# A change to a kernel

A Trainium2 kernel in raw Bass. Each change is traced through the code before it is run; then its result is given, and at the end why.

## The inputs

From the reference program:

~~~python
kernel_name = 'mk_seq_preln_d2_jaxref_r8_e9e58f'
~~~

The reference program's inputs, by name, type and shape:

~~~text
L0_attn_x: float32 [16, 256, 128]
L0_attn_Wq: float32 [128, 128]
L0_attn_bq: float32 [128]
L0_attn_Wk: float32 [128, 128]
L0_attn_bk: float32 [128]
L0_attn_Wv: float32 [128, 128]
L0_attn_bv: float32 [128]
L0_attn_Wg: float32 [128, 128]
L0_attn_bg: float32 [128]
L0_attn_Wo: float32 [128, 128]
L0_attn_bo: float32 [128]
L0_attn_gamma: float32 [128]
L0_attn_beta: float32 [128]
L0_ffn_gate_w: float32 [128, 64]
L0_ffn_gate_b: float32 [64]
L0_ffn_w1: float32 [64, 128, 512]
L0_ffn_b1: float32 [64, 512]
L0_ffn_w2: float32 [64, 512, 128]
L0_ffn_b2: float32 [64, 128]
L1_attn_W_kv_down: float32 [128, 128]
L1_attn_W_k_up: float32 [128, 128]
L1_attn_W_v_up: float32 [128, 128]
L1_attn_W_q: float32 [128, 128]
L1_attn_W_q_rope: float32 [128, 32]
L1_attn_W_k_rope: float32 [128, 32]
L1_attn_W_o: float32 [128, 128]
L1_ffn_Wr: float32 [8, 128]
L1_ffn_W1: float32 [8, 512, 128]
L1_ffn_W2: float32 [8, 128, 256]
~~~

## The kernel

This version passes the check below. Parts that the changes do not touch are left out, as marked.

~~~python
from contextlib import ExitStack
import numpy as np
import concourse.bass as bass
from concourse import mybir
ALU = mybir.AluOpType
ACT = mybir.ActivationFunctionType
AX = mybir.AxisListType
F32 = mybir.dt.float32
BF16 = mybir.dt.bfloat16
U32 = mybir.dt.uint32
U8 = mybir.dt.uint8
P = 128
B, T = 16, 256
NTOK = B * T
NT = NTOK // P
GT = 4
GN = GT * P
NG = NT // GT
GB = GN // T
# ... lines 20 to 29 left out
NH, HD, DR = 16, 8, 32
SCORE_SCALE = float(1.0 / np.sqrt(HD + DR))
ND = NH // 2
RD = 4
KR = 3 * DR
# ... lines 35 to 38 left out
E1, K1, F1 = 8, 2, 256
# ... lines 40 to 51 left out
class Chain:
    def __init__(self, eng, sem, group, n, base=0, first=0):
        self.eng, self.sem, self.base, self.n, self.k = eng, sem, group * n + base, n, first
    def __call__(self, ins):
        self.k += 1
        ins.then_inc(self.sem, 1)
        self.eng.wait_ge(self.sem, self.base + self.k)
    def end(self, last=None):
        last = self.n if last is None else last
        assert self.k == last, (self.k, last)
def after(g, n):
    return not isinstance(g, int) or g >= n
def within(g, n):
    return not isinstance(g, int) or g < n
# ... lines 66 to 87 left out
def build(nc, x, first_w, first_b, w1, b1t, w2, b2, second_w, W1t, W2t, out, const, masks, rope):
    with ExitStack() as ctx:
        def sb(name, shape, dt=F32):
            return ctx.enter_context(nc.sbuf_tensor("sb_" + name, shape, dt))
        def sem(name):
            return ctx.enter_context(nc.semaphore(name))
# ... lines 94 to 98 left out
        pairbank = [ctx.enter_context(nc.psum_tensor(f"banks{i}", [P, 1024], F32)) for i in range(2)]
        bank = [pairbank[i // 2][:, i % 2 * 512:(i % 2 + 1) * 512] for i in range(4)]
        bank += [ctx.enter_context(nc.psum_tensor(f"bank{i}", [P, 512], F32)) for i in range(4, 8)]
        X = sb("X", [P, NT, P])
# ... lines 103 to 106 left out
        ident = cst[:, 0:128]
        iota_e = cst[:, 256:320]
        mask_sb = sb("mask_sb", [P, NL, GT, P // 2], U8)
        tri = sb("tri", [P, P], BF16)
        ones = sb("ones", [P, P], BF16)
# ... lines 112 to 131 left out
        def eb(name, shape, dt=F32):
            return early.enter_context(nc.sbuf_tensor("sb_" + name, shape, dt))
# ... lines 134 to 156 left out
        r0 = eb("r0", [P, GT, K0])
# ... lines 158 to 167 left out
        gT = eb("gT", [P, 2, HC, P])
        b1T = eb("b1T", [P, E0, HC])
# ... lines 170 to 180 stand in the diff
        maskk = sb("maskk", [P, 2, P], BF16)
        gates = sb("gates", [P, NT, K0])
        gsum = sb("gsum", [P, NT])
        gidx = sb("gidx", [P, 2, GT, K0], U32)
# ... lines 185 to 205 stand in the diff
        xgT = sb("xgT", [P, GN])
        lg1 = sb("lg1", [P, GT, E1])
        best1 = sb("best1", [P, GT, 8])
        ix1 = sb("ix1", [P, GT, 8], U32)
        ixa = sb("ixa", [P, NT, K1])
# ... lines 211 to 221 stand in the diff
        ntile = sb("ntile", [P, E1])
        tend = sb("tend", [P, E1])
# ... lines 224 to 261 left out
        s_w2c, s_pre = sem("s_w2c"), sem("s_pre")
        s_gexp, s_gsub = sem("s_gexp"), sem("s_gsub")
        s_gat = [sem("s_gat0"), sem("s_gat1")]
# ... lines 265 to 274 stand in the diff
        s_shift = [sem(f"s_shift{i}") for i in range(RD)]
# ... lines 276 to 282 stand in the diff
        s_sg, s_ac, s_acTp, s_acT, s_ydp, s_yd = (sem(n) for n in "s_sg s_ac s_acTp s_acT s_ydp s_yd".split())
# ... lines 284 to 288 left out
        def stands_alone(eng):
            eng.sem_inc(s_step, 1)
# ... lines 291 to 293 left out
        def _(sp):
            sp.dma_start(X[:, 0:GT, :], x[0:GN, :].rearrange("(t p) d -> p t d", p=P)).then_inc(s_x, 16)
            for dst, src in ((cst[:], const[:, :]), (wa[:], first_w[:, :]), (ba[:], first_b.partition_broadcast(P)),
                             (mask_in[:], masks.rearrange("p (l n) -> p l n", l=NL))):
                sp.dma_start(dst, src).then_inc(s_const, 16)
            sp.dma_start(X[:, GT:NT, :], x[GN:NTOK, :].rearrange("(t p) d -> p t d", p=P)).then_inc(s_xmore, 16)
# ... lines 300 to 305 left out
            for a in range(8):
                sp.dma_start(z1[4 * a:4 * a + 4].rearrange("a p n -> p a n"), zrow[:].unsqueeze(1).broadcast_to([P, 4, 8 * PX])).then_inc(s_zero1, 16)
# ... lines 308 to 311 left out
            def weights(pair, i):
                e = pair * 2
                sp.dma_start(w1r[:, 2 * i:2 * i + 2, :], w1[bass.ds(e, 2)].rearrange("e d h -> d e h")).then_inc(s_w[i], 16)
                sp.dma_start(w2r[:, 2 * i:2 * i + 2].rearrange("p e c d -> p (e c) d"),
                             w2[bass.ds(e, 2)].rearrange("e (c p) d -> p (e c) d", p=P)).then_inc(s_w[i], 16)
            def slots(pair, q):
                sp.dma_start(xs[:, q, :], slots_in[bass.ds(pair * P, P), :]).then_inc(s_xs[q], 16)
            def store(pair, q):
                sp.wait_ge(s_ys, pair + 1)
                sp.dma_start(slots_out[bass.ds(pair * P, P), :], ys[:, q, :]).then_inc(s_yo[q], 16)
# ... lines 322 to 324 left out
            for p in range(2):
                sp.wait_ge(s_scat[p], 16 * GT * K0 * (NG // 2))
# ... lines 327 to 345 left out
            for dst, src in ((wc[:], second_w[:, :]), (rope_sb[:], rope[:, :])):
                sp.dma_start(dst, src).then_inc(s_w2c, 16)
            sp.wait_ge(s_pre, 1)
            for r in range(2):
                sp.dma_start(SK[KM + r:KM + r + 1].bitcast(F32), onerow[:]).then_inc(s_ones1, 16)
            sp.wait_ge(s_xa, 1)
            sp.dma_start(w1d[:], W1t.rearrange("p (e n) -> p e n", e=E1)).then_inc(s_wd, 16)
            sp.dma_start(w2d[:], W2t.rearrange("p (e c n) -> p e c n", e=E1, c=2)).then_inc(s_wd, 16)
            def write_parts(grp, side):
                g, p = grp.g, grp.par
                sp.wait_ge((s_ql, s_kl)[side], g + 1)
                for r, src in enumerate(((qkh, qkh, qkl), (qkh, qkl, qkh))[side]):
                    sp.dma_start(parts[p, side, r * HD:(r + 1) * HD].rearrange("d h n -> (d h) n"),
                                 src[:, side].bitcast(F32)).then_inc(s_parts, 16)
            def fill(grp, i):
# ... lines 361 to 373 stand in the diff
                sp.wait_ge(s_mT, g * ND + i + 1)
                for h in range(2):
                    sp.dma_start(SQ[KM + h:KM + h + 1, 2 * r:2 * r + 2, :].bitcast(F32), mT[8 * h:8 * h + 8, i % 2, :]
# ... lines 377 to 386 left out
            for p in range(2):
                sp.wait_ge(s_scat1[p], 16 * GT * K1 * (NG // 2))
            sp.wait_ge(s_zero1, 16 * 8)
            sp.wait_ge(s_tiles, 1)
            def tile_in(t, q):
                row = sp.value_load(tli[0:1, 1, bass.ds(t, 1)], min_val=0, max_val=E1 * REG - P)
                sp.dma_start(xd[:, q, :], rows1_in[bass.ds(row, P), :]).then_inc(s_xs[q], 16)
# ... lines 394 to 415 left out
            def result(g):
                sp.wait_ge(s_fin, g + 1)
                sp.dma_start(out_t[:, bass.ds(g * GT, GT), :], X[:, bass.ds(g * GT, GT), :]).then_inc(s_out, 16)
# ... lines 419 to 426 left out
            sp.wait_ge(s_out, 16 * NG)
        @block.gpsimd
        def _(pool):
# ... lines 430 to 435 left out
            def residuals(grp):
# ... lines 437 to 440 left out
                pool.tensor_tensor(xb[:, grp.par], xn[:, grp.par], bo_b.unsqueeze(1).broadcast_to([P, GT, P]),
                                   ALU.add).then_inc(s_xnb, 1)
                xt = X[:, bass.ds(g * GT, GT), :]
                pool.tensor_tensor(xt, xt, beta_b.unsqueeze(1).broadcast_to([P, GT, P]), ALU.add).then_inc(s_xnb, 1)
# ... lines 445 to 458 left out
            def gather0(grp):
                if after(grp.g, 2):
                    pool.wait_ge(s_radd, grp.g - 1)
                pool.tensor_copy(gidx[:, grp.par, :, 0:K0], gslot[:, bass.ds(grp.g * GT, GT), :]).then_inc(s_gidx, 1)
# ... lines 463 to 474 left out
            def scatter1(grp):
                g, p = grp.g, grp.par
                pool.wait_ge(s_row1, g + 1)
                for k in range(K1):
                    if k:
                        pool.wait_ge(s_scat1[p], 16 * GT * (K1 * grp.half + k))
                    stands_alone(pool)
                    pool.tensor_copy(xg[:, p, :, P], places[:, k, bass.ds(g * GT, GT)]).then_inc(s_place, 1)
                    pool.wait_ge(s_place, K1 * g + k + 1)
# ... lines 484 to 501 left out
        def _(act):
            act.wait_ge(s_const, 16 * NCONST)
            def norm_in(grp):
                act.wait_ge(s_xnTp, grp.g + 1)
                act.activation(xnT[:], bank[0][:], ACT.Copy).then_inc(s_xnT, 1)
# ... lines 507 to 515 left out
            def cross(grp):
                act.wait_ge(s_cross, grp.g + 1)
                act.activation(AXT[:], bank[4][:, 0:GB * P].rearrange("p (b n) -> p b n", b=GB), ACT.Copy).then_inc(s_axt, 1)
            def attended(grp):
                act.wait_ge(s_av, grp.g + 1)
                act.activation(OT[:], bank[5][:], ACT.Copy).then_inc(s_ot, 1)
            def router_in0(grp):
                act.wait_ge(s_xfTp, grp.g + 1)
                act.activation(xfT[:], bank[7][:], ACT.Copy).then_inc(s_xfT, 1)
# ... lines 525 to 530 left out
            with act.Fori(1, NPAIR // 2) as j:
                for p in range(2):
# ... lines 533 to 544 stand in the diff
                act.wait_ge((s_q1p, s_kp)[side], grp.g + 1)
                act.activation(qkh[:, side], bank[2][:], ACT.Copy).then_inc((s_qh, s_kh)[side], 1)
            def values_in(grp):
                act.wait_ge(s_v1p, grp.g + 1)
                act.activation(V1[:, grp.par, :, :, 0:HD], bank[2][:].rearrange("p (t h d) -> p t h d", t=GT, h=NH), ACT.Copy).then_inc(s_v1, 1)
            def shift_rows(grp, i):
                act.wait_ge(s_mTp, grp.g * ND + i + 1)
                if after(grp.g, 1) or i >= 2:
                    r = (i - 2) % RD
                    act.wait_ge(s_shift[r], 64 * grp.g + (32 * (1 + (i - 2) // RD) if i >= 2 else 0))
                act.activation(mT[:, i % 2, :], bank[7][0:16, 0:P], ACT.Copy).then_inc(s_mT, 1)
# ... lines 556 to 558 left out
            def raw_out(grp, i):
                act.wait_ge(s_pv, grp.g * (ND // 2) + i // 2 + 1)
                act.activation(raw[:], bank[6][:], ACT.Copy).then_inc(s_raw, 1)
            def attended_in(grp):
                act.wait_ge(s_attTp, grp.g + 1)
                act.activation(attT[:], bank[3][:], ACT.Copy).then_inc(s_attT, 1)
            def router_in(grp):
                act.wait_ge(s_xgTp, grp.g + 1)
                act.activation(xgT[:], bank[3][:], ACT.Copy).then_inc(s_xgT, 1)
            def some(i, lo, hi):
                def stage(grp):
                    for n in range(lo, hi):
                        exponentials(grp, i, n)
# ... lines 572 to 579 stand in the diff
                slots_of += [some(i, 0, 2)]
                if i % 2 == 0:
                    slots_of.append(((lambda k: lambda grp: raw_out(grp, k))((i - 1) % ND), 2 if i else 3))
                slots_of += [(shifts(k), lag), some(i, 2, 4)] + more.get(i, [])
# ... lines 584 to 586 left out
            def d_in(t, p):
                act.wait_ge(s_xsTp, NPAIR + t + 1)
                act.activation(xdT[:, p], bank[p][:, 0:P], ACT.Copy).then_inc(s_xsT, 1)
# ... lines 590 to 592 left out
            def d_out(t, p, q, wait):
# ... lines 594 to 596 left out
                act.activation(yd[:, q], bank[6 + p][:, 0:P], ACT.Copy).then_inc(s_yd, 1)
# ... lines 598 to 615 left out
        def _(dve):
# ... lines 617 to 625 left out
            dve.memset(ones[:], 1.0).then_inc(s_tri, 1)
            dve.wait_ge(s_tri, 2)
            def variance(i, link, src):
# ... lines 629 to 636 left out
                dve.tensor_scalar(ve[:, i, :], mv[:, i, :, 1], EPS, None, ALU.add).then_inc(s_ve[i], 1)
# ... lines 638 to 652 left out
            def norm(grp):
# ... lines 654 to 657 left out
                normalize(0, grp, X[:, bass.ds(g * GT, GT), :], xn[:, p]).then_inc(s_xn, 1)
            def values(grp):
# ... lines 660 to 663 left out
                dve.tensor_tensor(V[:, p], bank[3][:].rearrange("p (t n) -> p t n", t=GT),
                                  bv_b.unsqueeze(1).broadcast_to([P, GT, P]), ALU.add).then_inc(s_ve_, 1)
            def diagonal(grp):
# ... lines 667 to 670 left out
                dve.tensor_tensor(q, q, gg, ALU.mult).then_inc(s_upd, 1)
                if after(g, 2):
                    dve.wait_ge(s_av, g - 1)
                dve.tensor_tensor(AD[:, p].rearrange("p (t n) -> p t n", t=GT), bank[6][:].rearrange("p (t n) -> p t n", t=GT),
                                  ident.unsqueeze(1).broadcast_to([P, GT, P]), ALU.mult).then_inc(s_aev, 1)
                dve.wait_ge(s_aev, g * NLP + 1)
            def level(grp, lo, hi):
# ... lines 678 to 680 left out
                for lv in range(lo, hi):
# ... lines 682 to 684 left out
                    if m < 64:
# ... lines 686 to 688 left out
                        dve.tensor_tensor(blocks(k, m)[:, :, 0], blocks(k, m)[:, :, 0],
                                          t3[:, :, 1:2].broadcast_to([P, GN // m // 2, m]), ALU.mult).then_inc(s_upd, 1)
# ... lines 691 to 723 left out
            def post_c(grp):
# ... lines 725 to 727 left out
                normalize(2, grp, X[:, bass.ds(g * GT, GT), :], xf[:, p]).then_inc(s_xf, 1)
# ... lines 729 to 754 left out
            def place(grp):
# ... lines 756 to 762 left out
                dve.sem_inc(s_posr, 1)
# ... lines 764 to 772 left out
                dve.sem_inc(s_slot, 1)
# ... lines 774 to 784 left out
            def turn(pair, i):
                p = i % 2
                dve.wait_ge(s_hTp, pair + 1)
                dve.tensor_tensor(hT[:, p].rearrange("p c (e s) -> p c e s", e=2),
                                  bank[3 + p][:].rearrange("p (c e s) -> p c e s", c=HC, e=2),
                                  b1T[:, bass.ds(2 * pair, 2), :].rearrange("p e c -> p c e").unsqueeze(3).broadcast_to([P, HC, 2, CAP]),
                                  ALU.add).then_inc(s_hT, 1)
            def outputs(pair, i, lap):
# ... lines 793 to 796 left out
                dve.tensor_tensor(ys[:, q], bank[5 + i % 2][:, 0:P],
                                  b2_b[:, bass.ds(pair, 1)].rearrange("p o d -> p (o d)"), ALU.add).then_inc(s_ys, 1)
# ... lines 799 to 821 left out
            dve.memset(ones8[:], 1.0)
# ... lines 823 to 830 stand in the diff
                last = dve.tensor_scalar(maskk[:, h], Y[:, 0], -MASKED, MASKED, ALU.mult, ALU.add)
            link(last)
            link(dve.memset(V1[:, :, :, :, HD:HD + 1], 1.0))
            dve.sem_inc(s_pre, 1)
            link(dve.tensor_tensor(gates[:], top0[:], top0[:, :, 0:1].broadcast_to([P, NT, K0]), ALU.subtract))
            dve.sem_inc(s_gsub, 1)
            dve.wait_ge(s_gexp, 1)
            link(dve.tensor_reduce(gsum[:], gates[:], AX.X, ALU.add))
            link(dve.reciprocal(gsum[:], gsum[:]))
            link(dve.tensor_tensor(gates[:], gates[:], gsum[:].unsqueeze(2).broadcast_to([P, NT, K0]), ALU.mult))
# ... lines 841 to 846 stand in the diff
                dve.wait_ge(s_gat[p], 16 * GT * K0 * (grp.half + 1))
                for k in range(lo, hi):
                    for t in range(GT):
                        xt = X[:, bass.ds(g * GT + t, 1), :].rearrange("p o d -> p (o d)")
# ... lines 851 to 853 left out
                if hi == K0:
                    dve.sem_inc(s_radd, 1)
                link.end(hi)
            def combined_stats(grp):
                link = Chain(dve, c_C, grp.g, 5, first=3)
                variance(3, link, X[:, bass.ds(grp.g * GT, GT), :])
                link.end()
            def combined_norm(grp):
# ... lines 862 to 890 stand in the diff
            def maxima(grp, i, h):
# ... lines 892 to 922 stand in the diff
                link = Chain(dve, c_R, g, 3)
                dve.wait_ge(s_wo1, g + 1)
                xt = X[:, bass.ds(g * GT, GT), :]
                link(dve.tensor_tensor(xt, xt, bank[3][:].rearrange("p (t n) -> p t n", t=GT), ALU.add))
                dve.sem_inc(s_x3, 1)
                variance(4, link, xt)
                link.end()
            def output_norm(grp):
                g, p = grp.g, grp.par
                if after(g, 2):
                    dve.wait_ge(s_scat1[p], 16 * GT * K1 * grp.half)
# ... lines 934 to 940 stand in the diff
                for t in range(GT):
                    last = dve.max(best1[:, t, :], lg1[:, t, :])
                link(last)
                dve.tensor_copy(gt1[:, bass.ds(g * GT, GT), :], best1[:, :, 0:K1])
                for t in range(GT):
                    last = dve.max_index(ix1[:, t, :], best1[:, t, :], lg1[:, t, :])
# ... lines 947 to 969 stand in the diff
                link(dve.scalar_tensor_tensor(srow1[:, p], ixg, float(REG), posg, ALU.mult, ALU.add))
                dve.sem_inc(s_row1, 1)
                link.end()
# ... lines 973 to 976 left out
            def side(stage, which):
# ... lines 978 to 986 stand in the diff
                k, lag = next_duo(i, 2)
# ... lines 988 to 994 left out
            dve.sem_inc(s_gsub, 1)
            dve.wait_ge(s_tot, 1)
# ... lines 997 to 1010 left out
            dve.sem_inc(s_tiles, 1)
# ... lines 1012 to 1015 left out
            dve.sem_inc(s_tiles, 1)
            link.end()
            def d_act(t, p):
                dve.wait_ge(s_sg, t + 1)
                dve.tensor_tensor(ac[:, p], bank[2 + p][:, 0:F1], sg[:, p], ALU.mult).then_inc(s_ac, 1)
# ... lines 1021 to 1060 left out
        def _(pe):
# ... lines 1062 to 1141 left out
            def earlier0(grp):
# ... lines 1143 to 1146 left out
                for t in range(GT):
                    dst = bank[7][:, 256 + t * E0:256 + (t + 1) * E0]
# ... lines 1149 to 1158 left out
            def tokens_in(pair, i, lap):
                p, q = i % 2, i % NQ
                pe.wait_ge(s_xs[q], 16 * (lap * (PAIRS // NQ) + i // NQ + 1))
                pe.transpose(bank[7 * p][:, 0:P], xs[:, q, :], ident).then_inc(s_xsTp, 1)
# ... lines 1163 to 1204 left out
                pairs(lap)
            pairs(NROUND - 1, last_lap=True)
# ... lines 1207 to 1212 stand in the diff
                if after(g, 1):
                    pe.wait_ge(s_v1, g)
# ... lines 1215 to 1246 stand in the diff
                    bk = bank[b]
                    keys = SK[0:KM, 2 * r + h, :].rearrange("p (b c n) -> p b c n", b=GB, c=2)[:, b, ::-1, :]
# ... lines 1249 to 1253 left out
                                     skip_group_check=True)
                last.then_inc(s_max, 1)
# ... lines 1256 to 1262 stand in the diff
                    pe.wait_ge(s_norm, 2 * turned_pairs(g, i))
                pe.transpose(bank[7][0:16, 0:P], ms[:, i % 2, :].bitcast(F32), ident).then_inc(s_mTp, 1)
            def scores(grp, i, n):
                g, r = grp.g, i % RD
# ... lines 1267 to 1270 left out
                if n == 0:
                    pe.wait_ge(s_shift[r], 64 * g + (32 if i < RD else 64))
# ... lines 1273 to 1279 left out
            def values(grp, i):
                g, p = grp.g, grp.par
                pe.wait_ge(s_exp, (g * ND + i + 1) * 4)
                if i == 0:
                    pe.wait_ge(s_v1, g + 1)
# ... lines 1285 to 1297 left out
            def turn_values(grp, m):
# ... lines 1299 to 1301 left out
                pe.wait_ge(s_mT, g * ND + (2 * m + 4 if m < 3 or within(g, NG - 1) else ND))
# ... lines 1303 to 1309 stand in the diff
                pe.wait_ge(s_norm, 2 * (g + 1) * (ND // 2))
                if after(g, 1):
                    pe.wait_ge(s_row1, g)
                for t in range(GT):
                    last = pe.transpose(bank[3][:, t * P:(t + 1) * P], att[:, t, :], ident)
                last.then_inc(s_attTp, 1)
# ... lines 1316 to 1327 stand in the diff
            def logits1(grp):
                pe.wait_ge(s_xgT, grp.g + 1)
                for t in range(GT):
                    last = pe.matmul(bank[3][:, t * E1:(t + 1) * E1], xgT[:, t * P:(t + 1) * P], wr_sb[:], start=True, stop=True)
                last.then_inc(s_lg1, 1)
            def earlier1(grp):
                g = grp.g
# ... lines 1335 to 1347 stand in the diff
                        scores(grp, i, n)
                return stage, 2
# ... lines 1350 to 1356 stand in the diff
                slots_of += [some_scores(i, 0, 2), ((lambda k: lambda grp: values(grp, k))((i - 1) % ND), 2 if i else 3),
                             on(i, 1, turn_maxima), on(i, 2, max_scores, 0), some_scores(i, 2, 4)]
                if i % 2 == 0:
                    slots_of.append(((lambda m: lambda grp: turn_values(grp, m))((i // 2 - 1) % (ND // 2)), 2 if i else 3))
# ... lines 1361 to 1367 stand in the diff
                p = q % 2
                pe.wait_ge(s_xs[q], 16 * (NPAIR // NQ + lap + 1))
                pe.transpose(bank[p][:, 0:P], xd[:, q, 0:P], ident).then_inc(s_xsTp, 1)
# ... lines 1371 to 1411 left out
def constants():
# ... lines 1413 to 1421 left out
    for level, m in enumerate(LEVELS):
        j = np.arange(P)[:, None]
        i = np.array([i for i in range(P) if i // m % 2 == 1])[None]
        masks[:, level] = (j // m % 2 == 0) & (i // m == j // m + 1)
# ... lines 1426 to 1432 stand in the diff
        return w.reshape(P, NH, HD).transpose(0, 2, 1).reshape(P, NH * HD)
    def swapped(w):
        return np.concatenate([w[:, DR // 2:], w[:, :DR // 2]], 1)
# ... lines 1436 to 1438 left out
    out["first_b"] = np.concatenate([a["L0_attn_" + n] for n in ("bv", "bo", "gamma", "beta")] + [a["L0_ffn_gate_b"]])
    for n in ("w1", "w2", "b2"):
# ... lines 1441 to 1448 stand in the diff
    return {n: np.ascontiguousarray(v) for n, v in out.items()}
# ... lines 1450 to 1459 left out
~~~

## The check

Each version is built for the chip and then run in the instruction-level simulator with its race detector on. The run must end, and the outputs must be finite and agree with the reference within bounds. A version can fail by a data race, a semaphore race, a deadlock, NaN or inf, wrong values, a read of memory that it has not written, or a refusal by the build. The simulator fills memory that was never written with NaN and refuses most reads of bytes that still belong to an earlier tile. The race detector takes semaphore waits and drains, with what follows from them, as order. Queue order serves between TensorE's matmuls and transposes, except in the row-tile case below; on another engine it does not order a compute instruction's write after an earlier compute instruction's read, whatever the distance. It also counts as data races, when nothing orders them, two engines on one PSUM bank and 32-partition quadrant, reads included; two matmuls from different row tiles of one tiling mode into one bank and quadrant; and two Pool instructions in which different Q7 cores both read or both write the same 16 partitions, the cores being counted from each operand's start partition. A wait on an engine's compute instruction covers its earlier compute instructions. Most reads of SBUF or PSUM bytes last written under another tensor's name are refused, padding included.

## Change 1, to the kernel above

~~~diff
--- before.py
+++ after.py
@@ -170,11 +170,15 @@
         b2_b = eb("b2_b", [P, NPAIR, P])
         ys = eb("ys", [P, NQ, P])
         early.close()
-        wc = sb("wc", [P, 5 * P + 4 * DR + E1])
-        wkvd_sb, wku_sb, wvu_sb, wq1_sb, wo1_sb = (wc[:, i * P:(i + 1) * P] for i in range(5))
-        wqr_sb, wkr_sb = (wc[:, 5 * P + 2 * DR * i:5 * P + 2 * DR * (i + 1)] for i in range(2))
-        wr_sb = wc[:, 5 * P + 4 * DR:]
-        rope_sb = sb("rope", [2 * DR, T])
+        wc = sb("wc", [P, 6 * P + 4 * DR + E1])
+        wkvd_sb, wq1_sb, wo1_sb, half_sum = (wc[:, i * P:(i + 1) * P] for i in range(4))
+        wup_sb = wc[:, 4 * P:6 * P + 2 * DR]
+        wqr_sb = wc[:, 6 * P + 2 * DR:6 * P + 4 * DR]
+        wr_sb = wc[:, 6 * P + 4 * DR:]
+        wkvdT = sb("wkvdT", [P, P])
+        wf = sb("wf", [P, 2 * P + 4 * DR])
+        wk_sb1, wv_sb1, wrope_sb = (wf[:, i * P:(i + 1) * P] for i in range(3))
+        rope_sb = sb("rope", [P, T])
         identb = sb("identb", [P, P], BF16)
         ones8 = sb("ones8", [P, E1])
         maskq = sb("maskq", [P, 2, P], BF16)
@@ -185,21 +189,21 @@
         R = sb("R", [P, 2, GT * K0, P])
         xa = sb("xa", [P, GT, P])
         xaT = sb("xaT", [P, GN])
-        ckvT = sb("ckvT", [P, GN])
         qkh = sb("qkh", [P, 2, GN], F32R)
         qkl = sb("qkl", [P, 2, GN], F32R)
-        rt = sb("rt", [DR, 2, GN])
-        rp = sb("rp", [KR, 2, GN], F32R)
+        rt = sb("rt", [P, GN])
+        rh = sb("rh", [P, GN], F32R)
+        rl = sb("rl", [P, GN], F32R)
         SQ = sb("SQ", [P, 2 * RD, GN], F32R)
         SK = sb("SK", [P, 2 * RD, GN], F32R)
         V1 = sb("V1", [P, 2, GT, NH, 32])
-        mx = sb("mx", [P, 2, 2, GB, 2])
+        mx = sb("mx", [P, 2, 2, GB, 3])
         ms = sb("ms", [P, 2, 2 * 8], F32R)
         mT = sb("mT", [2 * 8, 2, P])
         onerow = sb("onerow", [2 * RD, GN])
         PT = sb("PT", [P, 2, 4, 384])
         raw = sb("raw", [P, GN])
-        rec = sb("rec", [P, 4, 4])
+        rec = sb("rec", [P, 2, 4, GB])
         att = sb("att", [P, GT, P])
         attT = sb("attT", [P, GN])
         xg = sb("xg", [P, 2, GT, PX])
@@ -211,11 +215,10 @@
         posa = sb("posa", [P, NT, K1])
         oh1 = sb("oh1", [P, GT, K1, E1])
         ohp1 = sb("ohp1", [P, GT, K1, E1])
-        M1 = sb("M1", [P, GT, E1])
-        M1b = sb("M1b", [P, GT, E1], BF16)
-        gcnt1 = sb("gcnt1", [P, E1])
-        count1 = sb("count1", [P, E1])
-        count1b = sb("count1b", [P, E1], BF16)
+        M1 = sb("M1", [P, E1, GT + 1])
+        M1b = sb("M1b", [P, E1, GT], BF16)
+        before1 = sb("before1", [P, E1, GT + 1], BF16)
+        within1 = sb("within1", [P, E1, GT + 1])
         srow1 = sb("srow1", [P, 2, GT, K1], U32)
         w1d = sb("w1d", [P, E1, 2 * F1])
         w2d = sb("w2d", [P, E1, 2, P])
@@ -265,10 +268,10 @@
         s_radd, s_gidx = sem("s_radd"), sem("s_gidx")
         s_ve += [sem("s_ve3"), sem("s_ve4")]
         s_rs += [sem("s_rs3"), sem("s_rs4")]
-        (s_xa, s_xaTp, s_xaT, s_ckvp, s_ckv, s_q1p, s_qh, s_ql, s_qr, s_rq, s_kp, s_kh, s_kl, s_v1p, s_v1, s_kr, s_rk,
+        (s_xa, s_xaTp, s_xaT, s_foldp, s_fold, s_q1p, s_qh, s_ql, s_ropep, s_rt, s_kp, s_kh, s_kl, s_v1p, s_v1, s_rot, s_rh, s_rl,
          s_parts, s_max, s_maxr, s_ms, s_mTp, s_mT, s_st, s_exp, s_pv, s_raw, s_rawTp, s_norm,
          s_attTp, s_attT, s_wo1, s_x3, s_xg, s_xgTp, s_xgT, s_lg1, s_M1, s_pos1, s_row1) = (
-            sem(n) for n in ("s_xa s_xaTp s_xaT s_ckvp s_ckv s_q1p s_qh s_ql s_qr s_rq s_kp s_kh s_kl s_v1p s_v1 s_kr s_rk "
+            sem(n) for n in ("s_xa s_xaTp s_xaT s_foldp s_fold s_q1p s_qh s_ql s_ropep s_rt s_kp s_kh s_kl s_v1p s_v1 s_rot s_rh s_rl "
                              "s_parts s_max s_maxr s_ms s_mTp s_mT s_st s_exp s_pv s_raw s_rawTp s_norm "
                              "s_attTp s_attT s_wo1 s_x3 s_xg s_xgTp s_xgT s_lg1 s_M1 s_pos1 s_row1").split())
         s_fill = [sem(f"s_fill{i}") for i in range(RD)]
@@ -276,7 +279,7 @@
         s_scat1 = [sem("s_scat1_0"), sem("s_scat1_1")]
         s_put = s_scat + s_scat1
         put_from = [16 * GT * K0 * (NG // 2)] * 2 + [16 * GT * K1 * (NG // 2)] * 2
-        c_C, c_N, c_R, c_T, c_Q = (sem(n) for n in ("c_C", "c_N", "c_R", "c_T", "c_Q"))
+        c_C, c_R, c_T, c_Q = (sem(n) for n in ("c_C", "c_R", "c_T", "c_Q"))
         s_fin1 = sem("s_fin1")
         s_tot, s_tiles = sem("s_tot"), sem("s_tiles")
         s_wd, s_xmore, s_place, s_dest = (sem(n) for n in ("s_wd", "s_xmore", "s_place", "s_dest"))
@@ -361,13 +364,15 @@
                 g, p, r = grp.g, grp.par, i % RD
                 if i == 0:
                     sp.wait_ge(s_parts, 96 * (g + 1))
-                    sp.wait_ge(s_rk, g + 1)
+                    sp.wait_ge(s_rl, g + 1)
                 if after(g, 1) or i >= RD:
                     sp.wait_ge(s_st, 4 * (g * ND + i - RD + 1))
+                if i < RD:
+                    for S, r0, n, src in ((SQ, 0, 2 * DR, rh[0:2 * DR]), (SQ, 2 * DR, DR, rl[0:DR]),
+                                          (SK, 0, DR, rl[2 * DR:3 * DR]), (SK, DR, 2 * DR, rh[2 * DR:4 * DR])):
+                        sp.dma_start(S[r0:r0 + n, 2 * r:2 * r + 2, :].bitcast(F32), src.bitcast(F32).unsqueeze(1).broadcast_to([n, 2, GN])
+                                     ).then_inc(s_fill[r], 16)
                 for side, S in ((0, SQ), (1, SK)):
-                    if i < RD:
-                        sp.dma_start(S[0:KR, 2 * r:2 * r + 2, :].bitcast(F32),
-                                     rp[:, side].bitcast(F32).unsqueeze(1).broadcast_to([KR, 2, GN])).then_inc(s_fill[r], 16)
                     sp.dma_start(S[KR:KM, 2 * r:2 * r + 2, :].bitcast(F32), parts[p, side, :, 2 * i:2 * i + 2, :]).then_inc(s_fill[r], 16)
             def shift(grp, i):
                 g, r = grp.g, i % RD
@@ -533,12 +538,20 @@
                     gelus(2 * j + p, p)
             act.wait_ge(s_gsub, 1)
             act.activation(gates[:], gates[:], ACT.Exp).then_inc(s_gexp, 1)
+            act.wait_ge(s_foldp, 1)
+            act.activation(wkvdT[:], bank[2][:, 0:P], ACT.Copy).then_inc(s_fold, 1)
+            act.wait_ge(s_foldp, 2)
+            act.activation(wf[:, 0:2 * P + 2 * DR], bank[3][:, 0:2 * P + 2 * DR], ACT.Copy).then_inc(s_fold, 1)
             def norm1_in(grp):
                 act.wait_ge(s_xaTp, grp.g + 1)
                 act.activation(xaT[:], bank[2][:], ACT.Copy).then_inc(s_xaT, 1)
-            def latent(grp):
-                act.wait_ge(s_ckvp, grp.g + 1)
-                act.activation(ckvT[:], bank[2][:], ACT.Copy).then_inc(s_ckv, 1)
+            def rope_upper(grp):
+                g = grp.g
+                if after(g, 1):
+                    for r in range(RD):
+                        act.wait_ge(s_fill[r], 128 * g - 32)
+                act.wait_ge(s_rot, g + 1)
+                act.activation(rh[:], bank[3][:], ACT.Copy).then_inc(s_rh, 1)
             def upper(grp, side):
                 if after(grp.g, 1):
                     act.wait_ge(s_parts, 96 * grp.g)
@@ -572,8 +585,8 @@
                 return stage, 2
             def shifts(i):
                 return lambda grp: shift_rows(grp, i)
-            more = {0: [(norm1_in, 1), (attended_in, 3)], 1: [(latent, 1)], 2: [(lambda grp: upper(grp, 0), 1)],
-                    3: [(lambda grp: upper(grp, 1), 1)], 4: [(values_in, 1)], 5: [(router_in, 3)]}
+            more = {0: [(norm1_in, 1), (attended_in, 3)], 1: [(lambda grp: upper(grp, 0), 1)],
+                    3: [(lambda grp: upper(grp, 1), 1), (rope_upper, 1)], 4: [(values_in, 1)], 5: [(router_in, 3)]}
             slots_of = []
             for i in range(ND):
                 k, lag = next_duo(i, 1)
@@ -823,8 +836,9 @@
             dve.tensor_copy(identb[:], ident)
             for h in range(2):
                 dve.tensor_scalar(maskq[:, h], cst[:, 128:256], MASKED, None, ALU.mult)
-            dve.memset(count1[:], 0.0)
-            dve.memset(count1b[:], 0.0)
+            dve.memset(M1[:, :, 0:1], 0.0)
+            dve.memset(within1[:, :, 0:1], 0.0)
+            dve.memset(within1[:, :, 1:GT + 1], 1.0)
             dve.memset(V1[:], 0.0)
             link(dve.tensor_tensor(Y[:, 0], cst[:, 128:256], ident, ALU.add))
             for h in range(2):
@@ -841,6 +855,7 @@
             link(dve.tensor_tensor(gates[:], gates[:], valid[:], ALU.mult))
             link.end()
             dve.wait_ge(s_w2c, 32)
+            dve.tensor_copy(wf[:, 2 * P + 2 * DR:], wqr_sb).then_inc(s_pre, 1)
             def combine(grp, lo, hi):
                 g, p = grp.g, grp.par
                 link = Chain(dve, c_C, g, 5, first=lo)
@@ -862,29 +877,13 @@
                 if after(grp.g, 1):
                     dve.wait_ge(s_xaTp, grp.g)
                 normalize(3, grp, X[:, bass.ds(grp.g * GT, GT), :], xa[:]).then_inc(s_xa, 1)
-            def rotate(grp, side):
-                g = grp.g
-                link = Chain(dve, c_N, g, 8, first=4 * side)
-                dve.wait_ge((s_qr, s_kr)[side], g + 1)
-                for h in range(2):
-                    last = dve.tensor_tensor(rt[:, h].rearrange("p (b t) -> p b t", b=GB),
-                                      bank[3][h * DR:(h + 1) * DR, :].rearrange("p (b t) -> p b t", b=GB),
-                                      rope_sb[h * DR:(h + 1) * DR, :].unsqueeze(1).broadcast_to([DR, GB, T]), ALU.mult)
-                link(last)
-            def rotated(grp, side):
-                g = grp.g
-                link = Chain(dve, c_N, g, 8, first=4 * side + 1)
-                if side == 0 and after(g, 1):
-                    for r in range(RD):
-                        dve.wait_ge(s_fill[r], 96 * g - 32)
-                link(dve.tensor_tensor(rt[:, 0], rt[:, 0], rt[:, 1], ALU.add))
-                for r in ((0, 1), (0, 2))[side]:
-                    last = dve.tensor_copy(rp[r * DR:(r + 1) * DR, side], rt[:, 0])
-                link(last)
-                r = (2, 1)[side]
-                link(dve.tensor_tensor(rp[r * DR:(r + 1) * DR, side], rt[:, 0], rp[0:DR, side].bitcast(F32), ALU.subtract))
-                dve.sem_inc((s_rq, s_rk)[side], 1)
-                link.end(4 * side + 4)
+            def rotate(grp):
+                dve.wait_ge(s_ropep, grp.g + 1)
+                dve.tensor_tensor(rt[:].rearrange("p (b t) -> p b t", b=GB), bank[3][:].rearrange("p (b t) -> p b t", b=GB),
+                                  rope_sb[:].unsqueeze(1).broadcast_to([P, GB, T]), ALU.mult).then_inc(s_rt, 1)
+            def rope_lower(grp):
+                dve.wait_ge(s_rh, grp.g + 1)
+                dve.tensor_tensor(rl[:], bank[3][:], rh[:].bitcast(F32), ALU.subtract).then_inc(s_rl, 1)
             def lower(grp, side):
                 dve.wait_ge((s_qh, s_kh)[side], grp.g + 1)
                 dve.tensor_tensor(qkl[:, side], bank[2][:], qkh[:, side].bitcast(F32), ALU.subtract).then_inc((s_ql, s_kl)[side], 1)
@@ -892,31 +891,30 @@
                 u = grp.g * ND + i
                 m = mx[:, i % 2]
                 dve.wait_ge(s_max, u * 2 + h + 1)
-                for c, lo, hi in ((0, P, 2 * P), (1, 2 * P, 4 * P)):
-                    last = dve.tensor_reduce(m[:, h, :, c], pairbank[0][:].rearrange("p (b n) -> p b n", b=GB)[:, :, lo:hi], AX.X, ALU.max)
-                last.then_inc(s_maxr, 1)
+                dve.tensor_reduce(m[:, h], pairbank[0][:].rearrange("p (b c n) -> p b c n", b=GB, c=4)[:, :, 1:4, :], AX.X, ALU.max
+                                  ).then_inc(s_maxr, 1)
                 if h == 1:
                     dve.wait_ge(s_maxr, u * 2 + 2)
-                    mm = m.rearrange("p h b c -> p (h b c)")
-                    dve.tensor_scalar(ms[:, i % 2, 0:8], mm, -1.0, None, ALU.mult).then_inc(s_ms, 1)
-                    dve.wait_ge(s_ms, 2 * u + 1)
-                    dve.scalar_tensor_tensor(ms[:, i % 2, 8:16], mm, -1.0, ms[:, i % 2, 0:8].bitcast(F32), ALU.mult, ALU.subtract).then_inc(s_ms, 1)
+                    mm = m.rearrange("p h b c -> p (h b) c")
+                    upper, lower = (ms[:, i % 2, 8 * j:8 * j + 8].rearrange("p (a c) -> p a c", c=2) for j in range(2))
+                    dve.tensor_tensor(mm[:, :, 1], mm[:, :, 1], mm[:, :, 2], ALU.max).then_inc(s_ms, 1)
+                    dve.wait_ge(s_ms, 3 * u + 1)
+                    dve.tensor_scalar(upper, mm[:, :, 0:2], -1.0, None, ALU.mult).then_inc(s_ms, 1)
+                    dve.wait_ge(s_ms, 3 * u + 2)
+                    dve.scalar_tensor_tensor(lower, mm[:, :, 0:2], -1.0, upper.bitcast(F32), ALU.mult, ALU.subtract).then_inc(s_ms, 1)
             def divide(grp, m):
                 g = grp.g
                 n = g * (ND // 2) + m
                 dve.wait_ge(s_rawTp, n + 1)
                 if m == 0 and after(g, 1):
                     dve.wait_ge(s_attTp, g)
-                v5 = bank[7][:].rearrange("p (u c h b d) -> p u c h b d", u=2, c=2, h=2, b=2)
-                dve.reciprocal(rec[:], bank[7][:].rearrange("p (u j d) -> p u j d", u=4, j=4)[:, :, :, HD]).then_inc(s_norm, 1)
+                v4 = bank[7][:].rearrange("p (c j b d) -> p c j b d", c=2, j=4, b=GB)
+                dve.reciprocal(rec[:].rearrange("p c j b -> p (c j b)"), bank[7][:].rearrange("p (a d) -> p a d", d=32)[:, :, HD]).then_inc(s_norm, 1)
                 dve.wait_ge(s_norm, 2 * n + 1)
-                r5 = rec[:].rearrange("p (u c) (h b) -> p u c h b", u=2, h=2)
                 for c in range(2):
-                    for b in range(2):
-                        h0 = 4 * m * HD
-                        last = dve.tensor_tensor(
-                            att[:, 2 * b + c, h0:h0 + 4 * HD].rearrange("p (u h d) -> p u h d", u=2, h=2),
-                            v5[:, :, c, :, b, 0:HD], r5[:, :, c, :, b].unsqueeze(3).broadcast_to([P, 2, 2, HD]), ALU.mult)
+                    last = dve.tensor_tensor(
+                        att[:, c::2, 4 * m * HD:4 * (m + 1) * HD].rearrange("p b (j d) -> p j b d", j=4),
+                        v4[:, c, :, :, 0:HD], rec[:, c].unsqueeze(3).broadcast_to([P, 4, GB, HD]), ALU.mult)
                 last.then_inc(s_norm, 1)
             def output_stats(grp):
                 g = grp.g
@@ -934,7 +932,7 @@
                 normalize(4, grp, X[:, bass.ds(g * GT, GT), :], xg[:, p, :, 0:P]).then_inc(s_xg, 1)
             def choose1(grp):
                 g, p = grp.g, grp.par
-                link = Chain(dve, c_Q, g, 11)
+                link = Chain(dve, c_Q, g, 10)
                 dve.wait_ge(s_lg1, g + 1)
                 link(dve.tensor_copy(lg1[:], bank[3][:, 0:GT * E1].rearrange("p (t e) -> p t e", t=GT)))
                 stands_alone(dve)
@@ -947,23 +945,23 @@
                 link(last)
                 ixg, posg = ixa[:, bass.ds(g * GT, GT), :], posa[:, bass.ds(g * GT, GT), :]
                 link(dve.tensor_copy(ixg, ix1[:, :, 0:K1]))
-                for t in range(GT):
-                    last = dve.tensor_tensor(oh1[:, t], iota_e[:, 0:E1].unsqueeze(1).broadcast_to([P, K1, E1]),
-                                         ixa[:, bass.ds(g * GT + t, 1), :].rearrange("p o k -> p (o k)").unsqueeze(2).broadcast_to([P, K1, E1]), ALU.is_equal)
-                link(last)
-                dve.tensor_tensor(M1b[:], oh1[:, :, 0], oh1[:, :, 1], ALU.add).then_inc(s_M1, 1)
-                link(dve.tensor_reduce(gcnt1[:], oh1[:].rearrange("p t k e -> p e (t k)"), AX.X, ALU.add))
-                link.end(6)
+                link(dve.tensor_tensor(oh1[:].rearrange("p t k e -> p (t k) e"), iota_e[:, 0:E1].unsqueeze(1).broadcast_to([P, GT * K1, E1]),
+                                       ixg.rearrange("p t k -> p (t k)").unsqueeze(2).broadcast_to([P, GT * K1, E1]), ALU.is_equal))
+                oh_e = oh1[:].rearrange("p t k e -> p k e t")
+                dve.tensor_tensor(M1b[:], oh_e[:, 0], oh_e[:, 1], ALU.add)
+                link(dve.tensor_tensor(M1[:, :, 1:GT + 1], oh_e[:, 0], oh_e[:, 1], ALU.add))
+                link(dve.tensor_tensor_scan(before1[:].rearrange("p e t -> p (e t)"), within1[:].rearrange("p e t -> p (e t)"),
+                                            M1[:].rearrange("p e t -> p (e t)"), 0.0, ALU.mult, ALU.add))
+                dve.sem_inc(s_M1, 1)
+                link.end(7)
             def place1(grp):
                 g, p = grp.g, grp.par
-                link = Chain(dve, c_Q, g, 11, first=6)
+                link = Chain(dve, c_Q, g, 10, first=7)
                 ixg, posg = ixa[:, bass.ds(g * GT, GT), :], posa[:, bass.ds(g * GT, GT), :]
                 dve.wait_ge(s_pos1, g + 1)
-                for t in range(GT):
-                    last = dve.tensor_tensor(ohp1[:, t], oh1[:, t], bank[3][:, 256 + t * E1:256 + (t + 1) * E1].unsqueeze(1).broadcast_to([P, K1, E1]), ALU.mult)
-                link(last)
-                link(dve.tensor_tensor(count1[:], count1[:], gcnt1[:], ALU.add))
-                link(dve.tensor_copy(count1b[:], count1[:]))
+                dve.tensor_copy(M1[:, :, 0], before1[:, :, GT])
+                link(dve.tensor_tensor(ohp1[:], oh1[:], bank[3][:, 256:256 + GT * E1].rearrange("p (e t) -> p t e", t=GT).unsqueeze(2)
+                                       .broadcast_to([P, GT, K1, E1]), ALU.mult))
                 link(dve.tensor_reduce(posg, ohp1[:], AX.X, ALU.add))
                 if after(g, 2):
                     dve.wait_ge(s_scat1[p], 16 * GT * K1 * grp.half)
@@ -978,9 +976,8 @@
                 return lambda grp: stage(grp, which), 1
             def choices(lo, hi):
                 return lambda grp: combine(grp, lo, hi), 0
-            before = {3: [side(rotated, 0)], 4: [side(rotated, 1)], 5: [choices(0, 1)], 6: [choices(2, 3)],
-                      7: [(combined_stats, 0)]}
-            behind = {1: [(output_stats, 3)], 2: [side(lower, 0), side(rotate, 0)], 3: [side(lower, 1), side(rotate, 1)],
+            before = {4: [(rope_lower, 1)], 5: [choices(0, 1)], 6: [choices(2, 3)], 7: [(combined_stats, 0)]}
+            behind = {1: [(output_stats, 3)], 2: [side(lower, 0), (rotate, 1)], 3: [side(lower, 1)],
                       4: [(output_norm, 3)], 5: [choices(1, 2)], 6: [(choose1, 3)], 7: [(place1, 3), (combined_norm, 0)]}
             slots_of = []
             for i in range(ND):
@@ -1207,6 +1204,11 @@
             pe.wait_ge(s_w2c, 32)
             pe.wait_ge(s_pre, 1)
             pe.wait_ge(s_ones1, 32)
+            pe.transpose(bank[2][:, 0:P], wkvd_sb, ident).then_inc(s_foldp, 1)
+            pe.wait_ge(s_fold, 1)
+            pe.matmul(bank[3][:, 0:2 * P + 2 * DR], wkvdT[:], wup_sb, start=True, stop=True).then_inc(s_foldp, 1)
+            pe.wait_ge(s_fold, 2)
+            pe.wait_ge(s_pre, 2)
             def norm1_in(grp):
                 g = grp.g
                 pe.wait_ge(s_xa, g + 1)
@@ -1215,32 +1217,30 @@
                 for t in range(GT):
                     last = pe.transpose(bank[2][:, t * P:(t + 1) * P], xa[:, t, :], ident)
                 last.then_inc(s_xaTp, 1)
-            def latent(grp):
+            def own_q(grp):
                 pe.wait_ge(s_xaT, grp.g + 1)
-                pe.matmul(bank[2][:], wkvd_sb[:], xaT[:], start=True, stop=True).then_inc(s_ckvp, 1)
-            def own_q(grp):
+                pe.matmul(bank[2][:], wq1_sb, xaT[:], start=True, stop=True).then_inc(s_q1p, 1)
+            def rope_in(grp):
                 g = grp.g
-                pe.wait_ge(s_ckv, g + 1)
-                pe.matmul(bank[2][:], wq1_sb[:], xaT[:], start=True, stop=True).then_inc(s_q1p, 1)
                 if after(g, 2):
                     pe.wait_ge(s_x3, g - 1)
-                pe.matmul(bank[3][0:2 * DR, :], wqr_sb[:], xaT[:], start=True, stop=True).then_inc(s_qr, 1)
+                pe.matmul(bank[3][:], wrope_sb, xaT[:], start=True, stop=True).then_inc(s_ropep, 1)
             def own_k(grp):
-                g = grp.g
-                pe.wait_ge(s_ql, g + 1)
-                pe.matmul(bank[2][:], wku_sb[:], ckvT[:], start=True, stop=True).then_inc(s_kp, 1)
-                pe.wait_ge(c_N, 8 * g + 1)
-                pe.matmul(bank[3][0:2 * DR, :], wkr_sb[:], ckvT[:], start=True, stop=True).then_inc(s_kr, 1)
+                pe.wait_ge(s_ql, grp.g + 1)
+                pe.matmul(bank[2][:], wk_sb1, xaT[:], start=True, stop=True).then_inc(s_kp, 1)
+            def rope_sum(grp):
+                pe.wait_ge(s_rt, grp.g + 1)
+                pe.matmul(bank[3][:], half_sum, rt[:], start=True, stop=True).then_inc(s_rot, 1)
             def own_v(grp):
                 pe.wait_ge(s_kl, grp.g + 1)
                 for t in range(GT):
-                    last = pe.matmul(bank[2][:, t * P:(t + 1) * P], ckvT[:, t * P:(t + 1) * P], wvu_sb[:], start=True, stop=True)
+                    last = pe.matmul(bank[2][:, t * P:(t + 1) * P], xaT[:, t * P:(t + 1) * P], wv_sb1, start=True, stop=True)
                 last.then_inc(s_v1p, 1)
             def max_scores(grp, i, h):
                 g, r = grp.g, i % RD
                 u = g * ND + i
                 if h == 0:
-                    pe.wait_ge(s_fill[r], 96 * g + (64 if i < RD else 96))
+                    pe.wait_ge(s_fill[r], 128 * g + (96 if i < RD else 128))
                 if h or i or after(g, 1):
                     pe.wait_ge(s_maxr, 2 * u + h)
                 for b in range(GB):
@@ -1256,7 +1256,7 @@
             def turn_maxima(grp, i):
                 g = grp.g
                 u = g * ND + i
-                pe.wait_ge(s_ms, 2 * u + 2)
+                pe.wait_ge(s_ms, 3 * u + 3)
                 if i or after(g, 1):
                     pe.wait_ge(s_mT, u)
                 if i >= 4 or after(g, 1):
@@ -1303,7 +1303,8 @@
                 if m or after(g, 1):
                     pe.wait_ge(s_norm, 2 * n)
                 for c in range(4):
-                    last = pe.transpose(bank[7][:, c * P:(c + 1) * P], raw[:, c * P:(c + 1) * P], ident)
+                    at = (c % 2 * 2 + c // 2) * P
+                    last = pe.transpose(bank[7][:, at:at + P], raw[:, c * P:(c + 1) * P], ident)
                 last.then_inc(s_rawTp, 1)
             def attended_in(grp):
                 g = grp.g
@@ -1316,12 +1317,12 @@
             def output1(grp):
                 pe.wait_ge(s_attT, grp.g + 1)
                 for t in range(GT):
-                    last = pe.matmul(bank[3][:, t * P:(t + 1) * P], attT[:, t * P:(t + 1) * P], wo1_sb[:], start=True, stop=True)
+                    last = pe.matmul(bank[3][:, t * P:(t + 1) * P], attT[:, t * P:(t + 1) * P], wo1_sb, start=True, stop=True)
                 last.then_inc(s_wo1, 1)
             def router_in(grp):
                 g, p = grp.g, grp.par
                 pe.wait_ge(s_xg, g + 1)
-                pe.wait_ge(s_rk, g + 3 if within(g, NG - 2) else NG)
+                pe.wait_ge(s_rl, g + 3 if within(g, NG - 2) else NG)
                 for t in range(GT):
                     last = pe.transpose(bank[3][:, t * P:(t + 1) * P], xg[:, p, t, 0:P], ident)
                 last.then_inc(s_xgTp, 1)
@@ -1335,13 +1336,9 @@
                 pe.wait_ge(s_M1, g + 1)
                 if after(g, 1):
                     pe.wait_ge(s_row1, g)
-                for t in range(GT):
-                    dst = bank[3][:, 256 + t * E1:256 + (t + 1) * E1]
-                    pe.matmul(dst, tri[:], M1b[:, t], start=True, stop=False)
-                    for u in range(t):
-                        pe.matmul(dst, ones[:], M1b[:, u], start=False, stop=False)
-                    last = pe.matmul(dst, ones[:], count1b[:], start=False, stop=True)
-                last.then_inc(s_pos1, 1)
+                dst = bank[3][:, 256:256 + GT * E1]
+                pe.matmul(dst, tri[:], M1b[:].rearrange("p e t -> p (e t)"), start=True, stop=False)
+                pe.matmul(dst, ones[:], before1[:, :, 0:GT], start=False, stop=True).then_inc(s_pos1, 1)
             def some_scores(i, lo, hi):
                 def stage(grp):
                     for n in range(lo, hi):
@@ -1350,7 +1347,7 @@
             def on(i, n, stage, *args):
                 k, lag = next_duo(i, n)
                 return lambda grp: stage(grp, k, *args), lag
-            more = {0: [(norm1_in, 1), (attended_in, 3)], 1: [(latent, 1), (output1, 3)], 2: [(own_q, 1)], 3: [(own_k, 1)],
+            more = {0: [(norm1_in, 1), (attended_in, 3)], 1: [(own_q, 1), (output1, 3)], 2: [(rope_in, 1)], 3: [(own_k, 1), (rope_sum, 1)],
                     4: [(own_v, 1)], 5: [(router_in, 3)], 6: [(logits1, 3)], 7: [(earlier1, 3)]}
             slots_of = []
             for i in range(ND):
@@ -1361,7 +1358,7 @@
                 slots_of += more[i] + [on(i, 2, max_scores, 1)]
             steps(pe, slots_of)
             pe.wait_ge(s_row1, NG)
-            pe.matmul(bank[0][:, 0:E1], ones[:], count1b[:], start=True, stop=True).then_inc(s_tot, 1)
+            pe.matmul(bank[0][:, 0:E1], ones[:], before1[:, :, GT], start=True, stop=True).then_inc(s_tot, 1)
             pe.wait_ge(s_wd, 32)
             pe.wait_ge(s_tiles, 1)
             def d_in(t, q, lap):
@@ -1426,7 +1423,7 @@
     inv = (1.0 / 10000.0 ** (np.arange(0, DR, 2, dtype=np.float32) / np.float32(DR))).astype(np.float32)
     angle = np.outer(np.arange(T, dtype=np.float32), inv).astype(np.float32)
     cos, sin = np.cos(angle).T, np.sin(angle).T
-    rope = np.ascontiguousarray(np.concatenate([cos, cos, -sin, sin], 0).astype(np.float32))
+    rope = np.ascontiguousarray(np.concatenate([cos, cos, -sin, sin] * 2, 0).astype(np.float32))
     return {"const": cst, "masks": masks.reshape(P, -1), "rope": rope}
 def layout(a):
     def by_dim(w):
@@ -1441,8 +1438,9 @@
         out[n] = a["L0_ffn_" + n]
     out["b1t"] = a["L0_ffn_b1"].reshape(E0, HC, P).transpose(2, 0, 1).reshape(P, E0 * HC)
     qr, kr = a["L1_attn_W_q_rope"], a["L1_attn_W_k_rope"]
-    out["second_w"] = np.concatenate([a["L1_attn_W_kv_down"], by_dim(a["L1_attn_W_k_up"]), a["L1_attn_W_v_up"],
-                                      by_dim(a["L1_attn_W_q"]), a["L1_attn_W_o"], qr, swapped(qr), kr, swapped(kr),
+    half_sum = np.kron(np.array([[0, 0, 1, 1], [0, 0, 1, 1], [1, 1, 0, 0], [1, 1, 0, 0]]), np.eye(DR)).astype(np.float32)
+    out["second_w"] = np.concatenate([a["L1_attn_W_kv_down"], by_dim(a["L1_attn_W_q"]), a["L1_attn_W_o"], half_sum,
+                                      by_dim(a["L1_attn_W_k_up"]), a["L1_attn_W_v_up"], kr, swapped(kr), qr, swapped(qr),
                                       a["L1_ffn_Wr"].T], 1)
     out["W1t"] = a["L1_ffn_W1"].transpose(2, 0, 1).reshape(P, E1 * 2 * F1)
     out["W2t"] = a["L1_ffn_W2"].reshape(E1, P, 2, F1 // 2).transpose(3, 0, 2, 1).reshape(P, E1 * F1)
~~~

### Trace

1. Hunks in order.
 - Weights: `wc` 776 to 904 columns, new `wkvdT`, `wf`, and `rope_sb` on 128 partitions.
 - Buffers: `ckvT` and `rp` go; `rh`, `rl` in; `rt`, `mx`, `rec`, `M1`, `M1b` reshaped; `before1`, `within1` replace the counters.
 - Semaphores: `s_foldp`, `s_fold`, `s_ropep`, `s_rt`, `s_rot`, `s_rh`, `s_rl` in; `s_ckvp`, `s_ckv`, `s_qr`, `s_rq`, `s_kr`, `s_rk`, `c_N` out.
 - SP: `fill` issues six DMAs for i < RD.
 - ACT: fold copies, `rope_upper`, and `upper(0)` moved to slot 1.
 - DVE: memsets, `wf` tail copy, `rotate`, `rope_lower`, `maxima`, `divide`, `choose1`, `place1`.
 - PE: fold, `rope_in`, `rope_sum`, `turn_values` positions, `earlier1`, final total.
 - Host: `rope` doubled, `second_w` reordered.

2. Weight columns. `second_w` is kv_down, q, o, half_sum (0 to 512), k_up, v_up (512 to 768), kr, swapped kr (768 to 832), qr, swapped qr (832 to 896), Wr (896 to 904). `wup_sb` is 512:832 and `wqr_sb` 832:896, which agrees. The fold is `wkvdT.T @ wup` = kv_down times [k_up v_up kr skr], 320 columns in one bank. `wrope_sb` is `wf[:,256:384]`: kr, skr, qr, sqr.

3. Rope algebra. Bank 3 rows hold kr, skr, qr, sqr in blocks of 32, and the doubled table gives cos and signed sin to each pair. Column blocks 0 and 1 of `half_sum` take rows 2 and 3, so outputs are q, q, k, k. Then SQ rows are qh, qh, ql and SK rows kl, kh, kh. The product is qh·kl + qh·kh + ql·kh, the same three terms as before in another order.

4. Are the fold's bytes written before use? PE waits `s_w2c` 32, transposes into bank 2, ACT copies, PE waits `s_fold` 1, multiplies into bank 3, ACT copies, PE waits `s_fold` 2 and `s_pre` 2. The `wf` tail is written by DVE after `dve.wait_ge(s_w2c, 32)`. The first sem_inc of `s_pre` precedes the copy's on one engine. DVE waits `s_gexp`, and ACT does Exp before `s_foldp`, so no cycle forms. Phase-one waits in the early region are left out. The new buffers are written after `s_w2c` or at the place of the old memsets.

5. Fill counts. For each r, i < 4 gives 6·16 = 96, and i + 4 gives 32, hence 128 per group. `max_scores` waits 128g + 96 or 128g + 128, matching. The second batch waits on `s_st`, whose scores follow the first fill. `rope_upper` at g = 1 waits 96, all reads of the old `rh` and `rl`. `rope_lower` waits `s_rh`, so it inherits that. The loop name `r0` is local to `fill`.

6. Bank 3 traffic. `rope_in` waits `s_x3`, g−1 for g ≥ 2. For g = 1, does anything order `rope_lower(0)` before it? PE's look-ahead `max_scores(0,0,0)` waits `s_fill[0]` ≥ 96, and that fill waits `s_rl` 1; it comes first in PE order. `rope_sum` waits `s_rt`; ACT reads after `s_rot`, DVE after `s_rh`; `router_in` waits `s_rl` g+3, which is the lag-1 group plus 1. The reads of ACT and DVE are thus ordered too.

7. Buffers between groups. `rt` is rewritten after `s_ropep` g+1, which covers PE's earlier `rope_sum(g-1)`. `rh` is rewritten after `s_rot` g+1, which follows `s_rt`, which follows `rope_lower(g-1)` on DVE. `xaT` is now read until `own_v`; the next `norm1_in` copy waits `s_xaTp`, later on PE. Bank 2: `own_q` waits `s_xaT`, `own_k` waits `s_ql`, `own_v` waits `s_kl`.

8. Deadlock? Chain for g: PE slot 2 `rope_in`, DVE behind 2 `rotate`, PE slot 3 `rope_sum`, ACT end of slot 3, DVE before 4. The fills of group g−1 for i ≤ 3 are already needed by PE's `max_scores` about slot 1. `own_k` needs `s_ql` from DVE behind 2 and `upper(0)` in ACT slot 1. No backward wait appears; the SP step list is left out.

9. `maxima`. One reduce over blocks 1 to 3 of two batches gives `[P,GB,3]`; block 2 and 3 merge into index 1. `s_ms` has three increments: waits 3u+1, 3u+2, and PE's 3u+3. The order (h b) c equals the former eight columns. Rewriting `mx[i%2]` two duos later comes after the waits of duo u+1.

10. `divide`. Chunks c = 0,1,2,3 go to positions 0,2,1,3, so bank 7 is (c, u, h, b, d) = (c, j, b, d). `att[:, c::2]` is token tile 2b+c, j = 2u+h. Three free dims, as before. `rec` is overwritten only after `s_rawTp`, for which PE waited `s_norm` 2n.

11. Routing. `within1` is 0 in column 0 and 1 elsewhere, so the scan gives before1[e,0] = carry and before1[e,t] = carry plus earlier tiles. Ones over partitions of columns 0:4 plus `tri` on `M1b` equals the former sum. Per-partition counts reach at most 32, exact in bf16. Column GT is copied to the next carry and totalled at the end. Both matmuls address 32 elements; the first has start, the second accumulates.

12. Chain counts. `choose1`: lg1, max, max_index, ixg, oh1, M1, scan = 7. `place1`: ohp1, posg, srow1 = 10. `before1` is rewritten after `s_pos1` in `place1`. The carry copy is covered by the following link's wait. `ohp1` has one PSUM input and three free dims: t step 1, k step 0, e step 4.

13. Space: +512 (wc), +512, +1536, −2048 (ckvT), −2048 (rt), small others about +200; it shrinks. Does the builder refuse a scan into bf16? The Trainium skill does not say; the engine computes in fp32 and values are small integers, and nothing printed shows a refusal.

14. Weighing. No fault was followed to a failure. The riskiest new access is the reuse of `rh` and `rl` under fill DMAs, closed by `act.wait_ge(s_fill[r], 128 * g - 32)`. The leftover doubt is the bf16 scan output and the left-out step lists. The forecast is that the version should pass.

Verdict before the run: it passes the check (chance of passing: 82 in 100).

### Result

The version passed the check. It also gave the right result on a Trainium2 chip.

## Why change 1 passed

A near version failed with a data race:

~~~text
RaceCondition: Single-core race (core 0)
WRITE(sb_wkvdT) without proper synchronization with prior op READ(sb_wkvdT) which is PE instruction #1098, but this WRITE is only synchronized with PE instructions through #1097.
Prior Instruction I-8483 :  PE Matmult wait:S[s_fold]>=1 out=[dt.float32@banks1_set+512:[[1024, 128], [1, 320]]] in=[dt.float32@sb_wc_set+512:[[904, 128], [1, 320]], dt.float32@sb_wkvdT_set:[[128, 128], [1, 128]]] start_tensor_calc=True stop_tensor_calc=True tile_size=(128, 128) tile_position=(0, 0)  update:S[s_foldp]++1
[cut]
~~~

From that version to this one:

~~~diff
--- before.py
+++ after.py
@@ -856,5 +856,5 @@
             link.end()
             dve.wait_ge(s_w2c, 32)
-            dve.tensor_copy(wf[:, 2 * P + 2 * DR:], wqr_sb).then_inc(s_fold, 1)
+            dve.tensor_copy(wf[:, 2 * P + 2 * DR:], wqr_sb).then_inc(s_pre, 1)
             def combine(grp, lo, hi):
                 g, p = grp.g, grp.par
@@ -933,5 +933,5 @@
             def choose1(grp):
                 g, p = grp.g, grp.par
-                link = Chain(dve, c_Q, g, 9)
+                link = Chain(dve, c_Q, g, 10)
                 dve.wait_ge(s_lg1, g + 1)
                 link(dve.tensor_copy(lg1[:], bank[3][:, 0:GT * E1].rearrange("p (t e) -> p t e", t=GT)))
@@ -957,5 +957,5 @@
             def place1(grp):
                 g, p = grp.g, grp.par
-                link = Chain(dve, c_Q, g, 9, first=7)
+                link = Chain(dve, c_Q, g, 10, first=7)
                 ixg, posg = ixa[:, bass.ds(g * GT, GT), :], posa[:, bass.ds(g * GT, GT), :]
                 dve.wait_ge(s_pos1, g + 1)
@@ -963,5 +963,5 @@
                 link(dve.tensor_tensor(ohp1[:], oh1[:], bank[3][:, 256:256 + GT * E1].rearrange("p (e t) -> p t e", t=GT).unsqueeze(2)
                                        .broadcast_to([P, GT, K1, E1]), ALU.mult))
-                dve.tensor_reduce(posg, ohp1[:], AX.X, ALU.add)
+                link(dve.tensor_reduce(posg, ohp1[:], AX.X, ALU.add))
                 if after(g, 2):
                     dve.wait_ge(s_scat1[p], 16 * GT * K1 * grp.half)
@@ -1208,5 +1208,6 @@
             pe.wait_ge(s_fold, 1)
             pe.matmul(bank[3][:, 0:2 * P + 2 * DR], wkvdT[:], wup_sb, start=True, stop=True).then_inc(s_foldp, 1)
-            pe.wait_ge(s_fold, 3)
+            pe.wait_ge(s_fold, 2)
+            pe.wait_ge(s_pre, 2)
             def norm1_in(grp):
                 g = grp.g
~~~

The near version breaks at the new weight fold. PE transposes into `bank[2]`, ACT copies that into `wkvdT`, and PE's matmul reads `wkvdT` behind `pe.wait_ge(s_fold, 1)`. That wait proves the ACT copy only if ACT alone can supply the first increment.

In this version the DVE copy of the rope columns ends in `.then_inc(s_pre, 1)`. So `s_fold` is raised only by the two ACT copies, in sequence, and PE asks for the DVE copy separately with `pe.wait_ge(s_pre, 2)`. The earlier `dve.sem_inc(s_pre, 1)` is on the same engine, before linked waits, so the count 2 includes the copy.

The near version had DVE increment `s_fold`, with a later wait for 3. The DVE copy depends only on earlier DVE work and `s_w2c`, so its increment could satisfy `wait:S[s_fold]>=1` before ACT wrote. The message shows this: PE #1098, the matmul reading `sb_wkvdT`, came before a WRITE synchronized only through #1097. The part of the message shown does not name the writer, but `wkvdT` is new in this change and the diff writes it in one place only, ACT's copy, which waits for `s_foldp` 1, the transpose, #1097.

The other lines that differ put the `posg` reduce under `link`, ahead of the `srow1` instruction that reads `posg`, and raise the chain from 9 to 10; the message does not concern them.

The rule comes from the code and message: a wait counts increments, not their source.

The trace in hindsight. The forecast was right. Step 4 decided it: it followed the fold through `s_foldp`, `s_fold` 1, `s_fold` 2 and `s_pre` 2, and placed the two `s_pre` increments on one engine. It did not ask who else could raise `s_fold`, the question the near version turns on; step 14 named the reuse of `rh` and `rl` instead.

Recounted, 96 + 32 = 128 per fill semaphore, chain ends 7 and 10, 32 matmul columns, and a smaller SBUF total all hold. 

The pass settles the open doubts of step 13, the scan into bf16, and of step 8, the left-out step lists. Step 4's early-region waits and step 8 rested on lines left out.

To carry over. When a change adds a handshake in which two engines prepare operands for a third, check for every intermediate threshold that only the intended producer can reach it. A second producer's increment on the same semaphore can release the reader before its data is written.
